# A change to a kernel

A Trainium2 kernel in raw Bass. Each change is traced through the code before it is run; then its result is given, and at the end why.

## The inputs

The reference program's inputs, by name, type and shape:

~~~text
x: float32 [3125, 32]
src: int32 [53125]
dst: int32 [53125]
edge_attr_32: float32 [53125, 32]
edge_attr_4: float32 [53125, 4]
L0_gnn_W1: float32 [32, 64]
L0_gnn_b1: float32 [64]
L0_gnn_W2: float32 [64, 256]
L0_gnn_b2: float32 [256]
L0_gnn_si_w0: float32 [8, 8]
L0_gnn_si_w1: float32 [8, 8]
L1_gnn_W1_l: float32 [32, 64]
L1_gnn_b1: float32 [64]
L1_gnn_W1_r: float32 [32, 64]
L1_gnn_W2_l: float32 [64, 32]
L1_gnn_b2: float32 [32]
L1_gnn_W2_r: float32 [64, 32]
~~~

## The kernel

This version passes the check below. Parts that the changes do not touch are left out, as marked.

~~~python
from contextlib import ExitStack
import numpy as np
import concourse.bass as bass
from concourse import mybir
from concourse.alu_op_type import AluOpType as ALU
F32 = mybir.dt.float32
I32 = mybir.dt.int32
I16 = mybir.dt.int16
BF16 = mybir.dt.bfloat16
F16 = mybir.dt.float16
U32 = mybir.dt.uint32
ACT = mybir.ActivationFunctionType
AX_X = mybir.AxisListType.X
NODES, EDGES, FEAT = 3125, 53125, 32
MUL = 8
HID0, HID1 = 64, 64
WCOLS = 4 * MUL * MUL
ALPHA, C110, SI_SCALE, EPS = 0.25, 1.0 / np.sqrt(3.0), 1.0 / np.sqrt(8.0), 1e-5
TILE = 125
BLOCKS = NODES // TILE
TILES = EDGES // TILE
GROUP = 5
GROUPS = TILES // GROUP
GEDGES = GROUP * TILE
WINDOW = 64
SHIFT = 6
BODY = 2
BODIES = GROUPS // BODY
USES = [(GROUPS + 1) // 2, GROUPS // 2]
PAIRS = GROUPS // 2
POOLED = PAIRS + 1
POOL_USES = [(POOLED + 1) // 2, POOLED // 2]
# ... lines 33 to 49 stand in the diff
    ident = np.eye(128, dtype=np.float32)
    iota = np.tile(np.arange(WINDOW, dtype=np.float32), (128, 1))
    fold = np.zeros((128, FEAT + 1), np.float32)
    fold[DEG, FEAT] = 1.0
    for o in range(MUL):
        fold[o, o] = fold[5 * MUL + o, o] = ALPHA
        for m in range(3):
# ... lines 57 to 63 stand in the diff
    ctx = ExitStack()
    with ctx:
        def sb(name, shape, dt=F32):
# ... lines 67 to 84 stand in the diff
        sage2_b = sb("sage2_b", [TILE, FEAT])
        src_all = sb("src_all", [TILE, TILES], U32)
        src_slot = [sb(f"src_slot{s}", [TILE, GROUP], U32) for s in range(2)]
        dst_raw = sb("dst_raw", [TILE, TILES], I32)
        dst_f = sb("dst_f", [TILE, TILES])
        dst_rel = sb("dst_rel", [TILE, TILES])
        dstg_raw = sb("dstg_raw", [GROUPS, GEDGES], I32)
        dstg_f = sb("dstg_f", [GROUPS, GEDGES])
        low_high = sb("low_high", [GROUPS, 3])
        diag = sb("diag", [GROUPS, 2, GROUPS])
        base0 = sb("base0", [128, 2, GROUPS])
        base = sb("base", [128, GROUPS])
        base_row = sb("base_row", [1, GROUPS], I32)
        span_f = sb("span_f", [1, 1])
        span_i = sb("span_i", [1, 1], I32)
        sh_all = sb("sh_all", [TILE, TILES, 4])
        shc_all = sb("shc_all", [TILE, TILES, 3])
        x = sb("x", [TILE, BLOCKS, FEAT])
        xc = sb("xc", [TILE, BLOCKS, FEAT])
        sq = sb("sq", [TILE, BLOCKS, FEAT])
# ... lines 105 to 116 stand in the diff
        dprod = sb("dprod", [TILE, GROUP, 3, MUL])
        z_av = [sb(f"z_av{s}", [TILE, GROUP, FEAT]) for s in range(2)]
# ... lines 119 to 125 stand in the diff
        src_b = sb("src_b", [TILE, TILES])
        key = sb("key", [TILE, TILES])
        inside = sb("inside", [TILE, TILES])
        pool_src = [sb(f"pool_src{s}", [TILE, GROUP], U32) for s in range(2)]
        pool_rows = [sb(f"pool_rows{s}", [TILE, GROUP, FEAT]) for s in range(2)]
        pool_hot = [sb(f"pool_hot{s}", [TILE, GROUP, WINDOW]) for s in range(2)]
        parts = sb("parts", [TILE, BLOCKS, 128], BF16)
        row_hot = sb("row_hot", [TILE, 2, GROUP, 128], BF16)
        column_hot = sb("column_hot", [TILE, 2, GROUP, COUNTS], BF16)
        counts = [sb(f"counts{s}", [128, COUNTS], F16) for s in range(2)]
        psum = ctx.enter_context(nc.psum_tensor("psum", [128, 8, BANK], F32))
        weights_ps = [psum[:TILE, 0:5, :].rearrange("p k n -> p (k n)")[:, s * GROUP * WCOLS:(s + 1) * GROUP * WCOLS]
                      .rearrange("p (t n) -> p t n", t=GROUP) for s in range(2)]
# ... lines 139 to 145 stand in the diff
        graph_in = sem("graph_in")
# ... lines 147 to 153 stand in the diff
        diag_summed = sem("diag_summed")
        var_ready = [sem(f"var_ready{k}") for k in range(2)]
        std_ready = [sem(f"std_ready{k}") for k in range(2)]
        h_ready = [sem(f"h_ready{k}") for k in range(2)]
        table_in = [sem(f"table_in{ph}") for ph in range(3)]
        h_turned = [sem(f"h_turned{k}") for k in range(2)]
# ... lines 160 to 168 stand in the diff
        y_ready = sem("y_ready")
        agg_turned = sem("agg_turned")
        out_ready = sem("out_ready")
        out_stored = sem("out_stored")
# ... lines 173 to 181 left out
        added = [sem(f"added{ph}") for ph in range(3)]
# ... lines 183 to 199 left out
        def passes(eng):
            eng.wait_ge(span_ready, 1)
            span = eng.value_load(span_i[0:1, 0:1], min_val=0, max_val=NODES - 1)
            return eng.snap((span >> SHIFT) + 1, min_val=1, max_val=(NODES - 1) // WINDOW + 1)
        def group_of(n0, u, i):
            return i, n0 + i, i % 2, u[i % 2] + i // 2, i >= 1, i >= 2
        def over_groups(eng, n_pass, lead, step, tail, begin=None):
            with eng.Fori(0, n_pass) as j:
                if begin is not None:
                    begin(j)
                n0 = eng.snap(j * GROUPS)
                u = [eng.snap(j * USES[s]) for s in range(2)]
                at = lambda i: (lambda k: group_of(n0, u, i + k) if 0 <= i + k < GROUPS else None)
                lead(at(0))
                for s in range(2):
                    step(at(s))
# ... lines 216 to 221 left out
                step(at(GROUPS - 1))
                tail(at(GROUPS), j)
        def nothing(group):
            pass
        def over_pairs(eng, n_pass, lead, step, tail, begin=None):
            with eng.Fori(0, n_pass) as j:
                if begin is not None:
                    begin(j)
                n0, c0, p0 = eng.snap(j * GROUPS), eng.snap(j * PAIRS), eng.snap(j * POOLED)
                u = [eng.snap(j * POOL_USES[s]) for s in range(2)]
                at = lambda m: (lambda k: (m + k, n0 + 2 * (m + k), c0 + (m + k), p0 + (m + k), (m + k) % 2,
                                           u[(m + k) % 2] + (m + k) // 2, m + k >= 1, m + k >= 2)
                                if m + k >= 0 else None)
                lead(at(0))
                for s in range(2):
                    step(at(s))
# ... lines 238 to 242 left out
                                             2 + s + k >= 1, 2 + s + k >= 2))
                tail(at(PAIRS), j)
        def of_block(t, b):
            return t[:, b:b + (TILE - 1) * BLOCKS + 1:BLOCKS]
# ... lines 247 to 264 stand in the diff
                i, n, s, use, _, third = group(0)
                if third:
                    sp.wait_ge(hid_summed, n - 1)
                sp.dma_start(ef[s][0:FEAT, :], ef_t_in[:, bass.ds(i * GEDGES, GEDGES)]).then_inc(ef_in[s], 16)
# ... lines 269 to 278 stand in the diff
                pool.wait_ge(src_copied, n + 1)
                if third:
                    pool.wait_ge(d_read, n - 1)
                    pool.wait_ge(factors_ready, n - 1)
                pool.wait_ge(table_in[0], 16)
                pool.nop(nofuse=True)
                for t in range(GROUP):
                    pool.indirect_dma_start(
                        out=gath[s][:, t, :], out_offset=None, in_=tables[0],
                        in_offset=bass.IndirectOffsetOnAxis(ap=src_slot[s][:, t:t + 1], axis=0),
                    ).then_inc(gathered[s], 16)
            def end(group, j):
                pool.wait_ge(added[0], (j + 1) * GROUPS)
            over_groups(pool, n_pass, nothing, gather, end)
            for ph in (1, 2):
                def gather_rows(pair, ph=ph):
# ... lines 295 to 298 left out
                    pool.wait_ge(table_in[ph], 16)
                    pool.nop(nofuse=True)
                    for t in range(GROUP):
                        pool.indirect_dma_start(
                            out=pool_rows[s][:, t, :], out_offset=None, in_=tables[ph],
                            in_offset=bass.IndirectOffsetOnAxis(ap=pool_src[s][:, t:t + 1], axis=0),
# ... lines 305 to 307 left out
                def end(pair, j, ph=ph):
                    gather_rows(pair(0))
                    pool.wait_ge(added[ph], (j + 1) * GROUPS)
# ... lines 311 to 316 stand in the diff
            act.dma_start(w2[0:HID0 + 1, :], w2_in).then_inc(par_in, 16)
            act.dma_start(sage1[:, :], sage1_in).then_inc(par_in, 16)
# ... lines 319 to 345 stand in the diff
                    act.wait_ge(gathered[s], use * (16 * GROUP))
                nc.scalar.copy(src_slot[s][:, :], src_all[:, bass.ds(i * GROUP, GROUP)]).then_inc(src_copied, 1)
            def relu(group):
# ... lines 349 to 352 left out
                for a, z, ps in hid_ps:
                    last = nc.scalar.activation(hid[s][0:HID0, a:z], ps, ACT.Relu, bias=b1[:, 0:1])
                last.then_inc(hid_ready, 1)
            def distances(to, i):
                for t in range(GROUP):
                    last = nc.scalar.activation(to[:, t, :], iota[:TILE, :], ACT.Abs,
                                                bias=dst_rel[:, bass.ds(i * GROUP + t, 1)])
                return last
            def one_hot(to, of):
                return nc.scalar.activation(to, of, ACT.Relu, bias=1.0, scale=-1.0)
            def group_one_hot(group):
# ... lines 364 to 370 left out
                one_hot(hot[s][:, :, :], distance[s][:, :, :]).then_inc(hot_ready, 1)
            def factors(group):
# ... lines 373 to 376 left out
                for t in range(GROUP):
                    nc.scalar.activation(z_av[s][:, t, :], gath[s][:, t, :], ACT.Copy,
                                         scale=sh_all[:, bass.ds(i * GROUP + t, 1), 0])
                nc.scalar.copy(z_sd[s][:, :, 0, :], gath[s][:, :, 0:MUL]).then_inc(factors_ready, 1)
# ... lines 381 to 392 left out
            def end(group, j):
                factors(group(-1))
                group_one_hot(group(-1))
# ... lines 396 to 403 stand in the diff
                    if third:
                        act.wait_ge(pool_in[ph - 1][s], use * (16 * GROUP))
                    nc.scalar.copy(pool_src[s][:, :], src_all[:, bass.ds(2 * m * GROUP, GROUP)]
# ... lines 407 to 416 left out
                def copy_counts(pair, ph=ph):
# ... lines 418 to 422 left out
                    nc.scalar.copy(counts[s][:, 0:first], psum[:, 4 * s, 0:first])
                    nc.scalar.copy(counts[s][:, first:].rearrange("p (k n) -> p k n", k=3),
                                   psum[:, 4 * s + 1:4 * s + 4, 0:rest]).then_inc(counts_ready[ph - 1], 1)
# ... lines 426 to 434 left out
                def end(pair, j, ph=ph):
                    copy_counts(pair(-1))
                    pool_one_hot(pair(0))
# ... lines 438 to 446 stand in the diff
                    act.wait_ge(y_ready, 1)
                    act.dma_start(tables[2].rearrange("(p b) f -> p b f", b=BLOCKS), h[:, :, :]).then_inc(table_in[2], 16)
            act.wait_ge(out_ready, 1)
            act.dma_start(out.rearrange("(p b) f -> p b f", b=BLOCKS), h[:, :, :]).then_inc(out_stored, 16)
        @block.tensor
        def _(pe):
            pe.wait_ge(diag_ready, 1)
            nc.tensor.matmul(psum[:, 7, 0:2 * GROUPS], ones[0:GROUPS, :], diag[:, :, :], start=True,
                             stop=True).then_inc(diag_summed, 1)
            def turn_h(k):
                pe.wait_ge(h_ready[k], 1)
# ... lines 458 to 464 stand in the diff
            pe.wait_ge(filled, 1)
            pe.wait_ge(h_t_ready[0], 1)
            for ph in range(3):
                def hidden(group):
# ... lines 469 to 472 left out
                    for a, z, ps in hid_ps:
                        last = nc.tensor.matmul(ps, w1[:, :], ef[s][:, a:z], start=True, stop=True)
                    last.then_inc(hid_summed, 1)
                def weights(group):
# ... lines 477 to 480 left out
                    for t in sorted(range(GROUP), key=lambda t: t == SHARED[s]):
                        if t == SHARED[s] and second:
                            pe.wait_ge(weights_read, n)
                        last = nc.tensor.matmul(weights_ps[s][:, t, :], hid[s][:, t * TILE:(t + 1) * TILE], w2[:, :],
                                                start=True, stop=True)
                    last.then_inc(weights_ready, 1)
                def window(group):
                    i, n, s, use, second, third = group
                    pe.wait_ge(msg_ready, n + 1)
                    pe.wait_ge(hot_ready, n + 1)
# ... lines 491 to 497 stand in the diff
                    pe.wait_ge(added[ph], (j + 1) * GROUPS)
                if ph == 0:
                    def ahead(group):
# ... lines 501 to 509 left out
                    with pe.Fori(0, n_pass) as j:
                        n0 = pe.snap(j * GROUPS)
                        u = [pe.snap(j * USES[s]) for s in range(2)]
                        at = lambda i: (lambda k: group_of(n0, u, i + k) if 0 <= i + k < GROUPS else None)
                        lead(at(0))
                        ahead(at(0))
# ... lines 516 to 518 left out
                                ahead(lambda k, s=s: (None, n + (s + k), (s + k) % 2,
                                                      u[(s + k) % 2] + b + (s + k) // 2, 2 + s + k >= 1, 2 + s + k >= 2))
                        ahead(at(GROUPS - 2))
# ... lines 522 to 540 stand in the diff
                        pe.wait_ge(edges_hot[ph - 1], counted * GROUP + (t + 1))
                        if t == 0 and third:
                            pe.wait_ge(added[ph], n - 2)
                        for k, (a, z) in enumerate(zip(COUNT_CUTS, COUNT_CUTS[1:])):
                            last = nc.tensor.matmul(psum[:, 4 * s + k, 0:z - a], row_hot[:, s, t, :],
                                                    column_hot[:, s, t, a:z], start=(t == 0), stop=(t == GROUP - 1))
                        last.then_inc(tile_counted[ph - 1], 1)
                    def counted_window(pair, ph=ph):
                        m, n, counted, _, s, _, _, _ = pair
                        pe.wait_ge(counts_ready[ph - 1], counted + 1)
                        for b in range(BLOCKS):
                            last = nc.tensor.matmul(counted_ps[s], parts[:, b, :],
                                                    counts[s][:TILE, b * WINDOW:(b + 1) * WINDOW],
                                                    start=(b == 0), stop=(b == BLOCKS - 1))
                        last.then_inc(summed[ph], 1)
                    def pooled_window(pair, ph=ph):
# ... lines 557 to 559 left out
                        for t in range(GROUP):
                            last = nc.tensor.matmul(pooled_ps[s], pool_rows[s][:, t, :], pool_hot[s][:, t, :],
                                                    start=(t == 0), stop=(t == GROUP - 1))
                        last.then_inc(summed[ph], 1)
# ... lines 564 to 569 left out
                    def end_pairs(pair, j, ph=ph):
                        counted_window(pair(-1))
                        pooled_window(pair(-1))
                        pe.wait_ge(added[ph], pair(0)[1] - 2)
                        pooled_window(pair(0))
# ... lines 575 to 587 stand in the diff
                                                    of_block(h1_t, b), sage2[:, :], start=True, stop=True)
                        last.then_inc(y_summed, 1)
                        pe.wait_ge(y_ready, 1)
# ... lines 591 to 597 stand in the diff
        def _(dve):
            vec = nc.vector
            steps = [0]
            def done(ins):
# ... lines 602 to 646 stand in the diff
                done(vec.reciprocal(stat[:, 3, :], stat[:, 2, :]))
                done(vec.tensor_tensor(xc[:, :, :], xc[:, :, :], spread(stat[:, 3, :], FEAT), ALU.mult))
                if k == 0:
                    vec.tensor_scalar(h[:, :, 0:MUL], xc[:, :, 0:MUL], 0.0, None, ALU.max)
                    vec.tensor_scalar(h[:, :, MUL:FEAT].rearrange("p b (m i) -> p b m i", m=3),
                                      xc[:, :, MUL:FEAT].rearrange("p b (i m) -> p b m i", m=3), 0.0, None,
                                      ALU.max).then_inc(h_ready[k], 1)
                else:
                    vec.tensor_scalar(h[:, :, :], xc[:, :, :], 0.0, None, ALU.max).then_inc(h_ready[k], 1)
            def spread(a, n):
# ... lines 657 to 662 stand in the diff
                                  dst_f[:, :].rearrange("p (g t) -> p g t", t=GROUP), ALU.subtract)
                vec.tensor_copy(base_row[:, :], base[0:1, :]).then_inc(base_ready[ph], 1)
                dve.wait_ge(base_ready[ph], j * 2 + 1)
            def move_windows(ph, j):
                dve.wait_ge(added[ph], (j + 1) * GROUPS)
                vec.tensor_scalar(base[:, :], base[:, :], float(WINDOW), float(NODES), ALU.add,
                                  ALU.min).then_inc(base_ready[ph], 1)
                dve.wait_ge(base_ready[ph], j * 2 + 2)
            def add_window(ph, group, sums, behind=False):
                i, n, s, use, _, _ = group
                at = dve.value_load(base_row[0:1, bass.ds(i, 1)], min_val=0, max_val=NODES)
# ... lines 674 to 681 stand in the diff
                dve.wait_ge(gathered[s], (use + 1) * (16 * GROUP))
                vec.tensor_tensor(dprod[:, :, :, :], gath[s][:, :, MUL:FEAT].rearrange("p t (m i) -> p t m i", m=3),
                                  shc.unsqueeze(3).to_broadcast([TILE, GROUP, 3, MUL]), ALU.mult).then_inc(d_read, 1)
            def sum_factor_d(group):
                i, n, s, use, _, _ = group
                dve.wait_ge(d_read, n + 1)
                vec.tensor_reduce(z_sd[s][:, :, 1, :], dprod[:, :, :, :].rearrange("p t m i -> p t i m"), AX_X,
                                  ALU.add).then_inc(d_ready, 1)
            def products(group):
# ... lines 691 to 695 left out
                vec.tensor_tensor(prod[:, :, 0, :, :], w[:, :, 0:64].rearrange("p t (i o) -> p t i o", i=MUL),
                                  z_av[s][:, :, 0:MUL].unsqueeze(3).to_broadcast([TILE, GROUP, MUL, MUL]), ALU.mult)
                vec.tensor_tensor(
                    prod[:, :, 1:4, :, :].rearrange("p t m i o -> p t (m i) o"),
                    w[:, :, 64:128].rearrange("p t (m n) -> p t m n", m=1).to_broadcast([TILE, GROUP, 3, 64]),
                    z_av[s][:, :, MUL:FEAT].unsqueeze(3).to_broadcast([TILE, GROUP, 3 * MUL, MUL]), ALU.mult)
                vec.tensor_tensor(prod[:, :, 4:6, :, :].rearrange("p t c i o -> p t (c i) o"),
                                  w[:, :, 128:256].rearrange("p t (i o) -> p t i o", o=MUL),
                                  z_sd[s][:, :, :, :].rearrange("p t c i -> p t (c i)").unsqueeze(3)
                                  .to_broadcast([TILE, GROUP, 2 * MUL, MUL]), ALU.mult).then_inc(weights_read, 1)
            def sum_products(group):
# ... lines 707 to 710 left out
                vec.tensor_reduce(msg[s][:, :, 0:SUMS].rearrange("p t (c o) -> p t c o", c=UNITS),
                                  prod[:, :, :, :, :].rearrange("p t c i o -> p t c o i"), AX_X,
                                  ALU.add).then_inc(products_summed, 1)
            def times_sh1(group):
                i, n, s, use, _, _ = group
                dve.wait_ge(products_summed, n + 1)
                vec.tensor_tensor(msg[s][:, :, SUMS:SH_SUMS].rearrange("p t (m o) -> p t m o", m=3),
                                  msg[s][:, :, 4 * MUL:5 * MUL].unsqueeze(2).to_broadcast([TILE, GROUP, 3, MUL]),
                                  sh_all[:, bass.ds(i * GROUP, GROUP), 1:4].unsqueeze(3)
                                  .to_broadcast([TILE, GROUP, 3, MUL]), ALU.mult).then_inc(msg_ready, 1)
            def messages(group):
                sum_factor_d(group(0))
                if group(-2) is not None:
                    add_window(0, group(-2), acc)
# ... lines 725 to 730 left out
            for ph in range(3):
                sums = acc if ph == 0 else stack if ph == 1 else acc
                done(vec.tensor_copy(base[:, :], base0[:, 0, :]))
                if ph == 0:
# ... lines 735 to 738 left out
                    def end(group, j):
                        add_window(0, group(-2), acc)
                        times_sh1(group(-1))
# ... lines 742 to 747 stand in the diff
                    done(vec.tensor_scalar(src_p[:, :], src_p[:, :], ROUND, None, ALU.subtract))
# ... lines 749 to 756 stand in the diff
                    steps[0] += 1
                    last.then_inc(step_dve, 1)
                    dve.wait_ge(step_dve, steps[0])
                    layernorm_relu(1)
                    vec.reciprocal(inv[:, :], degree[:, :]).then_inc(inv_ready, 1)
                else:
                    high, mid, low = (parts[:, :, k * FEAT:(k + 1) * FEAT] for k in range(PARTS))
                    done(vec.tensor_copy(high, h[:, :, :]))
                    done(vec.tensor_tensor(xc[:, :, :], h[:, :, :], high, ALU.subtract))
                    done(vec.tensor_copy(mid, xc[:, :, :]))
                    vec.tensor_tensor(low, xc[:, :, :], mid, ALU.subtract).then_inc(parts_ready[ph - 1], 1)
                    def add_pair_window(pair, pooled, ph=ph, sums=sums):
                        m, n, _, _, s, _, second, _ = pair
                        at = dve.value_load(base_row[0:1, bass.ds(2 * m + (1 - pooled), 1)], min_val=0, max_val=NODES)
                        dve.wait_ge(summed[ph], n + (1 + pooled))
# ... lines 772 to 778 stand in the diff
                        for t in range(GROUP):
                            if third:
                                dve.wait_ge(tile_counted[ph - 1], counted * GROUP + (t + 1 - 2 * GROUP))
                            e = (2 * m + 1) * GROUP + t
                            vec.tensor_scalar(row_hot[:, s, t, 0:TILE], columns[:TILE, 0:TILE],
                                              src_p[:, bass.ds(e, 1)], None, ALU.is_equal)
                            vec.tensor_scalar(column_hot[:, s, t, :], columns[:TILE, :],
                                              key[:, bass.ds(e, 1)], None, ALU.is_equal).then_inc(edges_hot[ph - 1], 1)
# ... lines 787 to 789 left out
                    def begin(j, ph=ph):
# ... lines 791 to 794 left out
                        vec.tensor_scalar(inside[:, :], dst_rel[:, :], -float(WINDOW), None, ALU.is_gt)
                        key_done(vec.tensor_tensor(key[:, :], src_b[:, :], dst_rel[:, :], ALU.subtract), 1)
                        key_done(vec.tensor_tensor(key[:, :], key[:, :], inside[:, :], ALU.mult), 2)
                        key_done(vec.tensor_scalar(inside[:, :], dst_rel[:, :], 0.0, None, ALU.is_le), 3)
                        key_done(vec.tensor_tensor(key[:, :], key[:, :], inside[:, :], ALU.mult), 4)
                        key_done(vec.tensor_scalar(key[:, :], key[:, :], -1.0, None, ALU.add), 5)
                    def end(pair, j, ph=ph):
# ... lines 802 to 804 left out
                        last_at = dve.value_load(base_row[0:1, GROUPS - 1:GROUPS], min_val=0, max_val=NODES)
                        dve.wait_ge(summed[ph], (j + 1) * GROUPS)
                        dve.wait_ge(added[ph], pair(0)[1])
                        to = sums[0:FEAT, bass.ds(last_at, WINDOW)]
# ... lines 809 to 819 stand in the diff
                            y = psum[:TILE, k, 0:(z - a) * 2 * FEAT].rearrange("p (b f) -> p b f", f=2 * FEAT)
                            vec.tensor_copy(h[:, a:z, :], y[:, :, 0:FEAT])
                            last = vec.tensor_tensor(x[:, a:z, :], x[:, a:z, :], y[:, :, FEAT:2 * FEAT], ALU.add)
                        done(last)
                        vec.tensor_tensor(x[:, :, :], x[:, :, :],
                                          sage2_b[:, :].unsqueeze(1).to_broadcast([TILE, BLOCKS, FEAT]),
                                          ALU.add).then_inc(y_ready, 1)
                    else:
# ... lines 828 to 836 stand in the diff
    from concourse.bass_utils import run_bass_kernel_spmd as _run
    a = {k: np.asarray(v) for k, v in inputs.items()}
    order = [0, 2, 1, 3]
    w2 = np.concatenate([a["L0_gnn_W2"], a["L0_gnn_b2"][None]], axis=0).reshape(HID0 + 1, 4, MUL * MUL)[:, order]
    laid = {
# ... lines 842 to 844 left out
        "dst_groups": a["dst"].reshape(GROUPS, GEDGES),
        "ef_t": a["edge_attr_32"].T,
        "sh": a["edge_attr_4"].reshape(TILES, TILE, 4).transpose(1, 0, 2),
        "w1": a["L0_gnn_W1"], "b1": a["L0_gnn_b1"].reshape(HID0, 1), "w2": w2.reshape(HID0 + 1, WCOLS),
        "si0": a["L0_gnn_si_w0"], "si1": a["L0_gnn_si_w1"],
        "sage1": np.concatenate([a["L1_gnn_W1_l"]] * PARTS + [a["L1_gnn_W1_r"]], axis=0),
        "sage1_b": a["L1_gnn_b1"].reshape(HID1, 1),
        "sage2": np.concatenate([a["L1_gnn_W2_l"], a["L1_gnn_W2_r"]], axis=1),
        "sage2_b": a["L1_gnn_b2"].reshape(1, FEAT),
        "const": constants(),
        "columns": np.arange(COUNTS, dtype=np.int16).reshape(1, COUNTS),
# ... lines 856 to 858 left out
    for name, v in laid.items():
        v = np.ascontiguousarray(v)
        arrays[f"in_{name}_dram"] = v
        args.append(nc.dram_tensor(f"in_{name}_dram", v.shape, mybir.dt.from_np(v.dtype), kind="ExternalInput").ap())
    args.append(nc.dram_tensor("out_dram", (NODES, FEAT), F32, kind="ExternalOutput").ap())
# ... lines 864 to 866 left out
~~~

## The check

Each version is built for the chip and then run in the instruction-level simulator with its race detector on. The run must end, and the outputs must be finite and agree with the reference within bounds. A version can fail by a data race, a semaphore race, a deadlock, NaN or inf, wrong values, a read of memory that it has not written, or a refusal by the build. The simulator fills memory that was never written with NaN and refuses most reads of bytes that still belong to an earlier tile.

## Change 1, to the kernel above

~~~diff
--- before.py
+++ after.py
@@ -33,17 +33,17 @@
 COUNTS = BLOCKS * WINDOW
 COUNT_CUTS = [0, 7 * WINDOW, 13 * WINDOW, 19 * WINDOW, COUNTS]
 PARTS = 3
-SUM_ROWS = PARTS * FEAT
 ROUND = float(3 << 22)
 assert BLOCKS * TILE == NODES and TILES * TILE == EDGES and GROUPS * GROUP == TILES
 assert GROUPS == BODIES * BODY + 1 and PAIRS % 2 == 0 and WINDOW == 1 << SHIFT
 UNITS = 6
 SUMS = UNITS * MUL
 SH_SUMS = SUMS + 3 * MUL
-DEG = 96
+DEG = SH_SUMS
+ROWS = PARTS * FEAT
 ACC = NODES + WINDOW
 OUT0 = FEAT + 1
-OUT0_BLOCKS = 15
+OUT0_BLOCKS = 13
 CHUNK = 500
 BANK = 512
 def constants():
@@ -57,7 +57,7 @@
             fold[(1 + m) * MUL + o, MUL + 3 * o + m] = ALPHA
             fold[SUMS + m * MUL + o, MUL + 3 * o + m] = ALPHA
     parts_sum = np.zeros((128, FEAT), np.float32)
-    parts_sum[:SUM_ROWS] = np.tile(np.eye(FEAT, dtype=np.float32), (PARTS, 1))
+    parts_sum[:ROWS] = np.tile(np.eye(FEAT, dtype=np.float32), (PARTS, 1))
     return np.concatenate([ident, iota, fold, parts_sum], axis=1)
 def gnn(nc, x_in, src_in, dst_tiles_in, dst_groups_in, ef_t_in, sh_in, w1_in, b1_in, w2_in, si0_in, si1_in,
         sage1_in, sage1_b_in, sage2_in, sage2_b_in, const_in, columns_in, out):
@@ -67,18 +67,20 @@
             return ctx.enter_context(nc.sbuf_tensor(name, shape, dt))
         def sem(name):
             return ctx.enter_context(nc.semaphore(name))
+        inv_row = nc.dram_tensor("inv_row", (1, NODES), F32, kind="Internal").ap()
         tables = [nc.dram_tensor(f"table{ph}", (NODES, FEAT), F32, kind="Internal").ap() for ph in range(3)]
         const = sb("const", [128, 128 + WINDOW + OUT0 + FEAT])
         ident, iota = const[:, 0:128], const[:, 128:128 + WINDOW]
         fold = const[:, 128 + WINDOW:128 + WINDOW + OUT0]
-        parts_sum = const[0:SUM_ROWS, 128 + WINDOW + OUT0:]
+        parts_sum = const[0:ROWS, 128 + WINDOW + OUT0:]
         columns = sb("columns", [128, COUNTS], I16)
         ones = sb("ones", [128, 128])
         eps = sb("eps", [128, 1])
+        eps_root = sb("eps_root", [128, 1])
         w1 = sb("w1", [128, HID0])
         b1 = sb("b1", [HID0, 1])
         w2 = sb("w2", [128, WCOLS])
-        si = sb("si", [FEAT, FEAT])
+        si = fold[ROWS:128, 0:FEAT]
         sage1 = sb("sage1", [128, HID1])
         sage1_b = sb("sage1_b", [HID1, 1])
         sage2 = sb("sage2", [HID1, 2 * FEAT])
@@ -105,12 +107,11 @@
         h = sb("h", [TILE, BLOCKS, FEAT])
         stat = sb("stat", [TILE, 4, BLOCKS])
         acc = sb("acc", [128, ACC])
-        h_t = sb("h_t", [HID1, NODES])
-        h1_t = h_t
+        h1_t = sb("h1_t", [HID1, NODES])
         stack = sb("stack", [128, ACC])
         degree = sb("degree", [TILE, BLOCKS])
         inv = sb("inv", [TILE, BLOCKS])
-        inv_deg = sb("inv_deg", [SUM_ROWS, NODES])
+        inv_deg = sb("inv_deg", [ROWS, NODES])
         gath = [sb(f"gath{s}", [TILE, GROUP, FEAT]) for s in range(2)]
         ef = [sb(f"ef{s}", [128, GEDGES]) for s in range(2)]
         hid = [sb(f"hid{s}", [128, GEDGES]) for s in range(2)]
@@ -119,7 +120,7 @@
         z_sd = [sb(f"z_sd{s}", [TILE, GROUP, 2, MUL]) for s in range(2)]
         distance = [sb(f"distance{s}", [TILE, GROUP, WINDOW]) for s in range(2)]
         prod = sb("prod", [TILE, GROUP, UNITS, MUL, MUL])
-        msg = [sb(f"msg{s}", [TILE, GROUP, 128]) for s in range(2)]
+        msg = [sb(f"msg{s}", [TILE, GROUP, ROWS]) for s in range(2)]
         hot = [sb(f"hot{s}", [TILE, GROUP, WINDOW]) for s in range(2)]
         src_f = sb("src_f", [TILE, TILES])
         src_p = sb("src_p", [TILE, TILES])
@@ -139,7 +140,7 @@
         SHARED = [GROUP - 1, 0]
         FIRST = (GROUP - 1) * TILE
         hid_ps = [(0, FIRST, psum[:HID0, 5, 0:FIRST]), (FIRST, GEDGES, psum[:HID0, 6, 0:TILE])]
-        window_ps = [psum[:, 7, 0:WINDOW]] * 2
+        window_ps = psum[0:ROWS, 7, 0:WINDOW]
         counted_ps = [psum[:, 4 * s, 0:WINDOW] for s in range(2)]
         pooled_ps = [psum[:FEAT, 4 * s + 1, 0:WINDOW] for s in range(2)]
         const_in_s = sem("const_in_s")
@@ -147,7 +148,8 @@
         x_in_s = sem("x_in_s")
         par_in = sem("par_in")
         filled = sem("filled")
-        si_zeroed = sem("si_zeroed")
+        groups_in = sem("groups_in")
+        eps_ready = sem("eps_ready")
         zeroed = sem("zeroed")
         span_ready = sem("span_ready")
         diag_ready = sem("diag_ready")
@@ -160,9 +162,9 @@
         h_t_ready = [sem(f"h_t_ready{k}") for k in range(2)]
         out0_summed = sem("out0_summed")
         inv_ready = sem("inv_ready")
-        inv_turned = sem("inv_turned")
-        inv_deg_ready = sem("inv_deg_ready")
-        mean_ready = [sem(f"mean_ready{k}") for k in range(2)]
+        inv_stored = sem("inv_stored")
+        inv_deg_in = sem("inv_deg_in")
+        mean_ready = sem("mean_ready")
         sage1_summed = sem("sage1_summed")
         h1_ready = sem("h1_ready")
         y_summed = sem("y_summed")
@@ -247,18 +249,18 @@
         block = ctx.enter_context(nc.Block())
         @block.sync
         def _(sp):
+            sp.dma_start(x[:, :, :], x_in.rearrange("(p b) f -> p b f", b=BLOCKS)).then_inc(x_in_s, 16)
+            sp.dma_start(dstg_raw[:, :], dst_groups_in).then_inc(groups_in, 16)
             sp.dma_start(const[:, :], const_in).then_inc(const_in_s, 16)
-            sp.dma_start(dstg_raw[:, :], dst_groups_in).then_inc(graph_in, 16)
-            sp.dma_start(x[:, :, :], x_in.rearrange("(p b) f -> p b f", b=BLOCKS)).then_inc(x_in_s, 16)
+            sp.dma_start(src_all[:, :], src_in.bitcast(U32)).then_inc(graph_in, 16)
             sp.dma_start(dst_raw[:, :], dst_tiles_in).then_inc(graph_in, 16)
-            sp.dma_start(src_all[:, :], src_in.bitcast(U32)).then_inc(graph_in, 16)
             sp.dma_start(sh_all[:, :, :], sh_in).then_inc(graph_in, 16)
-            sp.dma_start(columns[:, :], columns_in.broadcast_to([128, COUNTS])).then_inc(par_in, 16)
-            sp.wait_ge(si_zeroed, 1)
+            sp.wait_ge(const_in_s, 16)
             sp.dma_start(si[0:MUL, 0:MUL], si0_in).then_inc(par_in, 16)
             for m in range(3):
                 sp.dma_start(si[MUL * (m + 1):MUL * (m + 2), MUL + m:MUL + m + 3 * MUL - 2:3], si1_in,
                              allow_slow_non_contiguous=True).then_inc(par_in, 16)
+            sp.dma_start(columns[:, :], columns_in.broadcast_to([128, COUNTS])).then_inc(par_in, 16)
             n_pass = passes(sp)
             sp.wait_ge(zeroed, 1)
             def load_edges(group):
@@ -269,10 +271,25 @@
             def end(group, j):
                 sp.wait_ge(added[0], (j + 1) * GROUPS)
             over_groups(sp, n_pass, nothing, load_edges, end)
+            sp.wait_ge(inv_ready, 1)
+            sp.dma_start(inv_row.rearrange("o (p b) -> (o p) b", b=BLOCKS), inv[:, :]).then_inc(inv_stored, 16)
+            sp.wait_ge(inv_stored, 16)
+            sp.wait_ge(table_in[1], 16)
+            sp.dma_start(inv_deg[:, :], inv_row.broadcast_to([ROWS, NODES])).then_inc(inv_deg_in, 16)
             sp.wait_ge(out_stored, 16)
         @block.gpsimd
         def _(pool):
-            nc.gpsimd.memset(si[:, :], 0.0).then_inc(si_zeroed, 1)
+            gps = nc.gpsimd
+            gps.memset(eps[:, :], EPS).then_inc(eps_ready, 1)
+            gps.memset(w1[:, :], 0.0)
+            gps.memset(ef[0][:, :], 0.0)
+            gps.memset(ef[1][:, :], 0.0)
+            gps.memset(w2[:, :], 0.0).then_inc(zeroed, 1)
+            gps.memset(ones[:, :], 1.0)
+            for s in range(2):
+                gps.memset(msg[s][:, :, DEG:ROWS], 1.0)
+                gps.memset(hid[s][:, :], 1.0)
+            gps.memset(acc[:, :], 0.0).then_inc(filled, 1)
             n_pass = passes(pool)
             def gather(group):
                 i, n, s, use, _, third = group(0)
@@ -311,6 +328,8 @@
                 over_pairs(pool, n_pass, nothing, step, end)
         @block.scalar
         def _(act):
+            act.wait_ge(eps_ready, 1)
+            nc.scalar.activation(eps_root[:, :], eps[:, :], ACT.Sqrt)
             act.wait_ge(zeroed, 1)
             act.dma_start(w1[0:FEAT, :], w1_in).then_inc(par_in, 16)
             act.dma_start(b1[:, :], b1_in).then_inc(par_in, 16)
@@ -319,27 +338,25 @@
             act.dma_start(sage1_b[:, :], sage1_b_in).then_inc(par_in, 16)
             act.dma_start(sage2[:, :], sage2_in).then_inc(par_in, 16)
             act.dma_start(sage2_b[:, :], sage2_b_in.broadcast_to([TILE, FEAT])).then_inc(par_in, 16)
-            act.wait_ge(filled, 1)
-            def turned_out(to):
-                rows = to.shape[0]
-                to = to.rearrange("f (p b) -> f b p", b=BLOCKS)
-                for c in range(0, BLOCKS, 4):
-                    w = min(4, BLOCKS - c)
-                    last = nc.scalar.copy(to[:, c:c + w, :],
-                                          psum[:rows, c // 4, 0:w * TILE].rearrange("f (b p) -> f b p", b=w))
-                return last
             def std_and_table(k):
                 act.wait_ge(var_ready[k], 1)
                 nc.scalar.activation(stat[:, 2, :], stat[:, 1, :], ACT.Sqrt, bias=eps[:TILE, :],
                                      scale=1.0 / FEAT).then_inc(std_ready[k], 1)
                 act.wait_ge(h_ready[k], 1)
                 act.dma_start(tables[k].rearrange("(p b) f -> p b f", b=BLOCKS), h[:, :, :]).then_inc(table_in[k], 16)
-                act.wait_ge(h_turned[k], 1)
-                turned_out(h_t[0:FEAT, :] if k == 0 else stack[SUM_ROWS:128, 0:NODES]).then_inc(h_t_ready[k], 1)
+                if k == 0:
+                    act.wait_ge(filled, 1)
+                to = (acc, stack)[k][ROWS:128, 0:NODES].rearrange("f (p b) -> f b p", b=BLOCKS)
+                for c in range(0, BLOCKS, 4):
+                    w = min(4, BLOCKS - c)
+                    act.wait_ge(h_turned[k], c // 4 + 1)
+                    last = nc.scalar.copy(to[:, c:c + w, :],
+                                          psum[:FEAT, c // 4, 0:w * TILE].rearrange("f (b p) -> f b p", b=w))
+                last.then_inc(h_t_ready[k], 1)
             std_and_table(0)
             n_pass = passes(act)
             act.wait_ge(par_in, 16 * 12)
-            act.wait_ge(graph_in, 64)
+            act.wait_ge(graph_in, 48)
             def copy_src(group):
                 i, n, s, use, _, third = group
                 if third:
@@ -396,8 +413,6 @@
                 act.wait_ge(added[0], (j + 1) * GROUPS)
             over_groups(act, n_pass, lead, ahead, end, begin)
             std_and_table(1)
-            act.wait_ge(inv_turned, 1)
-            turned_out(inv_deg[:, :]).then_inc(inv_deg_ready, 1)
             for ph in (1, 2):
                 def copy_pool_src(pair, ph=ph):
                     m, n, _, pooled, s, use, _, third = pair
@@ -438,9 +453,9 @@
                     act.wait_ge(added[ph], (j + 1) * GROUPS)
                 over_pairs(act, n_pass, lead, step, end, begin)
                 if ph == 1:
-                    act.wait_ge(sage1_summed, 1)
                     for k, a in enumerate(range(0, NODES, CHUNK)):
                         w = min(CHUNK, NODES - a)
+                        act.wait_ge(sage1_summed, k + 1)
                         last = nc.scalar.activation(h1_t[:, a:a + w], psum[:HID1, k, 0:w], ACT.Relu,
                                                     bias=sage1_b[:, 0:1])
                     last.then_inc(h1_ready, 1)
@@ -458,7 +473,8 @@
                 for b in range(BLOCKS):
                     last = nc.tensor.transpose(psum[:FEAT, b // 4, (b % 4) * TILE:(b % 4 + 1) * TILE], h[:, b, :],
                                                ident[:TILE, :TILE])
-                last.then_inc(h_turned[k], 1)
+                    if b % 4 == 3 or b == BLOCKS - 1:
+                        last.then_inc(h_turned[k], 1)
             turn_h(0)
             n_pass = passes(pe)
             pe.wait_ge(par_in, 16 * 12)
@@ -491,7 +507,7 @@
                     if second:
                         pe.wait_ge(added[0], n)
                     for t in range(GROUP):
-                        last = nc.tensor.matmul(window_ps[s], msg[s][:, t, :], hot[s][:, t, :],
+                        last = nc.tensor.matmul(window_ps, msg[s][:, t, :], hot[s][:, t, :],
                                                 start=(t == 0), stop=(t == GROUP - 1))
                     last.then_inc(summed[0], 1)
                 def end(group, j, ph=ph):
@@ -522,19 +538,13 @@
                         ahead(at(GROUPS - 1))
                         end(None, j)
                     for b in range(BLOCKS):
-                        to = psum[:TILE, b // OUT0_BLOCKS, (b % OUT0_BLOCKS) * OUT0:(b % OUT0_BLOCKS + 1) * OUT0]
-                        nc.tensor.matmul(to, of_block(acc, b), fold, start=True, stop=False)
-                        last = nc.tensor.matmul(to[:, 0:FEAT], of_block(h_t[0:FEAT, :], b), si[:, :], start=False, stop=True)
-                    last.then_inc(out0_summed, 1)
+                        last = nc.tensor.matmul(psum[:TILE, b // OUT0_BLOCKS, (b % OUT0_BLOCKS) * OUT0:
+                                                     (b % OUT0_BLOCKS + 1) * OUT0],
+                                                of_block(acc, b), fold, start=True, stop=True)
+                        if b in (OUT0_BLOCKS - 1, BLOCKS - 1):
+                            last.then_inc(out0_summed, 1)
                     turn_h(1)
                     pe.wait_ge(h_t_ready[1], 1)
-                    pe.wait_ge(inv_ready, 1)
-                    for b in range(BLOCKS):
-                        last = nc.tensor.matmul(psum[:SUM_ROWS, b // 4, (b % 4) * TILE:(b % 4 + 1) * TILE],
-                                                inv[:, b:b + 1].to_broadcast([TILE, SUM_ROWS]), ident[:TILE, :TILE],
-                                                start=True, stop=True)
-                    last.then_inc(inv_turned, 1)
-                    pe.wait_ge(inv_deg_ready, 1)
                 else:
                     def count_tile(pair, t, ph=ph):
                         m, n, counted, _, s, _, _, third = pair
@@ -575,13 +585,12 @@
                         pe.wait_ge(added[ph], (j + 1) * GROUPS)
                     pe.wait_ge(parts_ready[ph - 1], 1)
                     over_pairs(pe, n_pass, nothing, step, end_pairs)
-                    pe.wait_ge(mean_ready[ph - 1], 1)
                     if ph == 1:
                         for k, a in enumerate(range(0, NODES, CHUNK)):
                             w = min(CHUNK, NODES - a)
-                            last = nc.tensor.matmul(psum[:HID1, k, 0:w], sage1[:, :], stack[:, a:a + w], start=True,
-                                                    stop=True)
-                        last.then_inc(sage1_summed, 1)
+                            pe.wait_ge(mean_ready, k + 1)
+                            nc.tensor.matmul(psum[:HID1, k, 0:w], sage1[:, :], stack[:, a:a + w], start=True,
+                                             stop=True).then_inc(sage1_summed, 1)
                         pe.wait_ge(h1_ready, 1)
                         for b in range(BLOCKS):
                             last = nc.tensor.matmul(psum[:TILE, b // 8, (b % 8) * 2 * FEAT:(b % 8 + 1) * 2 * FEAT],
@@ -591,7 +600,7 @@
                     else:
                         for b in range(BLOCKS):
                             last = nc.tensor.matmul(psum[:TILE, b // 16, (b % 16) * FEAT:(b % 16 + 1) * FEAT],
-                                                    of_block(acc[0:SUM_ROWS, :], b), parts_sum, start=True,
+                                                    of_block(acc[0:ROWS, :], b), parts_sum, start=True,
                                                     stop=True)
                         last.then_inc(agg_turned, 1)
         @block.vector
@@ -602,45 +611,10 @@
                 steps[0] += 1
                 ins.then_inc(step_dve, 1)
                 dve.wait_ge(step_dve, steps[0])
-            vec.memset(w1[:, :], 0.0)
-            for s in range(2):
-                vec.memset(ef[s][:, :], 0.0)
-            vec.memset(w2[:, :], 0.0).then_inc(zeroed, 1)
-            vec.memset(eps[:, :], EPS)
-            vec.memset(ones[:, :], 1.0)
-            vec.memset(acc[:, :], 0.0)
-            vec.memset(stack[0:SUM_ROWS, :], 0.0)
-            vec.memset(parts[:, :, SUM_ROWS:128], 0.0)
-            vec.memset(row_hot[:, :, :, TILE:128], 0.0)
-            for s in range(2):
-                vec.memset(msg[s][:, :, SH_SUMS:DEG], 0.0)
-                vec.memset(msg[s][:, :, DEG:128], 1.0)
-                done(vec.memset(hid[s][HID0:128, :], 0.0))
-                last = vec.memset(hid[s][HID0:HID0 + 1, :], 1.0)
-            last.then_inc(filled, 1)
-            dve.wait_ge(const_in_s, 16)
-            dve.wait_ge(const_in_s, 16)
-            dve.wait_ge(graph_in, 64)
-            done(vec.tensor_copy(dstg_f[:, :], dstg_raw[:, :]))
-            vec.tensor_reduce(low_high[:, 0:1], dstg_f[:, :], AX_X, ALU.min)
-            done(vec.tensor_reduce(low_high[:, 1:2], dstg_f[:, :], AX_X, ALU.max))
-            done(vec.tensor_tensor(low_high[:, 2:3], low_high[:, 1:2], low_high[:, 0:1], ALU.subtract))
-            vec.tensor_scalar(diag[:, 0, :], ident[:GROUPS, :GROUPS], low_high[:, 0:1], None, ALU.mult)
-            vec.tensor_scalar(diag[:, 1, :], ident[:GROUPS, :GROUPS], low_high[:, 2:3], None,
-                              ALU.mult).then_inc(diag_ready, 1)
-            dve.wait_ge(diag_summed, 1)
-            done(vec.tensor_copy(base0[:, :, :], psum[:, 7, 0:2 * GROUPS].rearrange("p (k g) -> p k g", k=2)))
-            done(vec.tensor_reduce(span_f[:, :], base0[0:1, 1, :], AX_X, ALU.max))
-            vec.tensor_copy(span_i[:, :], span_f[:, :]).then_inc(span_ready, 1)
-            vec.tensor_copy(dst_f[:, :], dst_raw[:, :])
-            vec.tensor_scalar(shc_all[:, :, :], sh_all[:, :, 1:4], float(C110), None, ALU.mult)
-            dve.wait_ge(par_in, 16 * 12)
-            done(vec.tensor_scalar(si[:, :], si[:, :], float(SI_SCALE), None, ALU.mult))
             def layernorm_relu(k):
                 done(vec.tensor_reduce(stat[:, 0, :], x[:, :, :], AX_X, ALU.add))
                 done(vec.tensor_scalar(stat[:, 0, :], stat[:, 0, :], 1.0 / FEAT, None, ALU.mult))
-                done(vec.tensor_tensor(xc[:, :, :], x[:, :, :], stat[:, 0, :].broadcast_to_dim(FEAT)
-                                       if False else spread(stat[:, 0, :], FEAT), ALU.subtract))
+                done(vec.tensor_tensor(xc[:, :, :], x[:, :, :], spread(stat[:, 0, :], FEAT), ALU.subtract))
                 done(vec.tensor_tensor(sq[:, :, :], xc[:, :, :], xc[:, :, :], ALU.mult))
                 vec.tensor_reduce(stat[:, 1, :], sq[:, :, :], AX_X, ALU.add).then_inc(var_ready[k], 1)
                 dve.wait_ge(std_ready[k], 1)
@@ -657,6 +631,25 @@
                 return a.unsqueeze(2).to_broadcast([a.shape[0], a.shape[1], n])
             dve.wait_ge(x_in_s, 16)
             layernorm_relu(0)
+            dve.wait_ge(const_in_s, 16)
+            dve.wait_ge(groups_in, 16)
+            done(vec.tensor_copy(dstg_f[:, :], dstg_raw[:, :]))
+            vec.tensor_reduce(low_high[:, 0:1], dstg_f[:, :], AX_X, ALU.min)
+            done(vec.tensor_reduce(low_high[:, 1:2], dstg_f[:, :], AX_X, ALU.max))
+            done(vec.tensor_tensor(low_high[:, 2:3], low_high[:, 1:2], low_high[:, 0:1], ALU.subtract))
+            vec.tensor_scalar(diag[:, 0, :], ident[:GROUPS, :GROUPS], low_high[:, 0:1], None, ALU.mult)
+            vec.tensor_scalar(diag[:, 1, :], ident[:GROUPS, :GROUPS], low_high[:, 2:3], None,
+                              ALU.mult).then_inc(diag_ready, 1)
+            dve.wait_ge(diag_summed, 1)
+            done(vec.tensor_copy(base0[:, :, :], psum[:, 7, 0:2 * GROUPS].rearrange("p (k g) -> p k g", k=2)))
+            done(vec.tensor_reduce(span_f[:, :], base0[0:1, 1, :], AX_X, ALU.max))
+            vec.tensor_copy(span_i[:, :], span_f[:, :]).then_inc(span_ready, 1)
+            dve.wait_ge(graph_in, 48)
+            vec.tensor_copy(dst_f[:, :], dst_raw[:, :])
+            vec.tensor_scalar(shc_all[:, :, :], sh_all[:, :, 1:4], float(C110), None, ALU.mult)
+            dve.wait_ge(par_in, 16 * 12)
+            done(vec.tensor_scalar(si[:, :], si[:, :], float(SI_SCALE), None, ALU.mult))
+            dve.wait_ge(filled, 1)
             n_pass = passes(dve)
             def place_windows(ph, j):
                 vec.tensor_tensor(dst_rel[:, :].rearrange("p (g t) -> p g t", t=GROUP), spread(base[:TILE, :], GROUP),
@@ -674,8 +667,8 @@
                 dve.wait_ge(summed[ph], n + 1)
                 if behind:
                     dve.wait_ge(added[ph], n)
-                to = sums[:, bass.ds(at, WINDOW)]
-                vec.tensor_tensor(to, to, window_ps[s], ALU.add).then_inc(added[ph], 1)
+                to = sums[0:ROWS, bass.ds(at, WINDOW)]
+                vec.tensor_tensor(to, to, window_ps, ALU.add).then_inc(added[ph], 1)
             def factor_d(group):
                 i, n, s, use, _, _ = group
                 shc = shc_all[:, bass.ds(i * GROUP, GROUP), :]
@@ -742,6 +735,9 @@
                         add_window(0, group(-1), acc, behind=True)
                         move_windows(0, j)
                     over_groups(dve, n_pass, lead, messages, end, begin)
+                    vec.memset(stack[0:ROWS, :], 0.0)
+                    vec.memset(parts[:, :, ROWS:128], 0.0)
+                    vec.memset(row_hot[:, :, :, TILE:128], 0.0)
                     done(vec.tensor_copy(src_f[:, :], src_all[:, :].bitcast(I32)))
                     done(vec.tensor_scalar(src_p[:, :], src_f[:, :], 1.0 / BLOCKS, 0.5 / BLOCKS - 0.5, ALU.mult, ALU.add))
                     done(vec.tensor_scalar(src_p[:, :], src_p[:, :], ROUND, None, ALU.add))
@@ -749,8 +745,8 @@
                     done(vec.tensor_scalar(src_b[:, :], src_p[:, :], -float(BLOCKS), None, ALU.mult))
                     done(vec.tensor_tensor(src_b[:, :], src_f[:, :], src_b[:, :], ALU.add))
                     done(vec.tensor_scalar(src_b[:, :], src_b[:, :], float(WINDOW), 1.0, ALU.mult, ALU.add))
-                    dve.wait_ge(out0_summed, 1)
                     for k, (a, z) in enumerate(((0, OUT0_BLOCKS), (OUT0_BLOCKS, BLOCKS))):
+                        dve.wait_ge(out0_summed, k + 1)
                         got = psum[:TILE, k, 0:(z - a) * OUT0].rearrange("p (b f) -> p b f", f=OUT0)
                         last = vec.tensor_tensor(x[:, a:z, :], x[:, a:z, :], got[:, :, 0:FEAT], ALU.add)
                         vec.tensor_scalar(degree[:, a:z], got[:, :, FEAT], 1.0, None, ALU.max)
@@ -772,7 +768,7 @@
                         if second or pooled:
                             dve.wait_ge(added[ph], n + pooled)
                         to, window = (sums[0:FEAT, bass.ds(at, WINDOW)], pooled_ps[s]) if pooled else (
-                            sums[0:SUM_ROWS, bass.ds(at, WINDOW)], counted_ps[s][0:SUM_ROWS, :])
+                            sums[0:ROWS, bass.ds(at, WINDOW)], counted_ps[s][0:ROWS, :])
                         vec.tensor_tensor(to, to, window, ALU.add).then_inc(added[ph], 1)
                     def step(pair, ph=ph):
                         m, n, counted, _, s, _, _, third = pair(0)
@@ -809,11 +805,13 @@
                         vec.tensor_tensor(to, to, pooled_ps[PAIRS % 2], ALU.add).then_inc(added[ph], 1)
                         move_windows(ph, j)
                     over_pairs(dve, n_pass, nothing, step, end, begin)
-                    dve.wait_ge(inv_deg_ready, 1)
-                    vec.tensor_tensor(sums[0:SUM_ROWS, 0:NODES], sums[0:SUM_ROWS, 0:NODES], inv_deg[:, :],
-                                      ALU.mult).then_inc(mean_ready[ph - 1], 1)
                     if ph == 1:
-                        vec.memset(acc[0:SUM_ROWS, :], 0.0)
+                        dve.wait_ge(inv_deg_in, 16)
+                        for a in range(0, NODES, CHUNK):
+                            z = min(a + CHUNK, NODES)
+                            vec.tensor_tensor(stack[0:ROWS, a:z], stack[0:ROWS, a:z], inv_deg[:, a:z],
+                                              ALU.mult).then_inc(mean_ready, 1)
+                        vec.memset(acc[0:ROWS, :], 0.0)
                         dve.wait_ge(y_summed, 1)
                         for k, a in enumerate(range(0, BLOCKS, 8)):
                             z = min(a + 8, BLOCKS)
@@ -828,9 +826,9 @@
                         dve.wait_ge(agg_turned, 1)
                         dve.wait_ge(table_in[2], 16)
                         for k, (a, z) in enumerate(((0, 16), (16, BLOCKS))):
-                            last = vec.tensor_tensor(h[:, a:z, :], x[:, a:z, :],
-                                                     psum[:TILE, k, 0:(z - a) * FEAT].rearrange(
-                                                         "p (b f) -> p b f", f=FEAT), ALU.add)
+                            done(vec.tensor_tensor(h[:, a:z, :], psum[:TILE, k, 0:(z - a) * FEAT].rearrange(
+                                "p (b f) -> p b f", f=FEAT), spread(inv[:, a:z], FEAT), ALU.mult))
+                            last = vec.tensor_tensor(h[:, a:z, :], x[:, a:z, :], h[:, a:z, :], ALU.add)
                         last.then_inc(out_ready, 1)
 def kernel(**inputs):
     import concourse.bacc as _bacc
~~~

### Trace

1. The diff, hunk by hunk.
   - Constants: `DEG` 96 to 72; `SUM_ROWS` becomes `ROWS` = 96; `OUT0_BLOCKS` 15 to 13.
   - Buffers: new DRAM `inv_row`; new `eps_root`; `si` becomes `fold[96:128, 0:32]`; `h_t` goes and `h1_t` gets its own [64, 3125]; `msg` narrows to 96 columns; `window_ps` becomes `psum[0:96, 7, 0:64]`.
   - Semaphores: `groups_in`, `eps_ready`, `inv_stored`, `inv_deg_in` are new; `mean_ready` becomes one; `si_zeroed`, `inv_turned`, `inv_deg_ready` go.
   - Sync: loads reordered, `si` waits on `const_in_s`, `inv` goes through DRAM into `inv_deg`.
   - GpSimd: takes the memsets of `eps`, `w1`, `ef`, `w2`, `ones`, `msg`, `hid`, `acc`.
   - Scalar: early Sqrt; the transposed `h` is copied out per bank into `acc` or `stack` rows 96 to 127; `sage1_summed` is awaited per chunk.
   - Tensor: `h_turned` per bank, one `out0` matmul per block, the `inv` turn removed, `mean_ready` per chunk.
   - Vector: startup memsets removed, layernorm first, later memsets of `stack`, `parts`, `row_hot`; means only in phase 1, phase 2 scales by `inv`.

2. Folding `si` into `fold`. `constants()` writes fold rows only up to 48 + 16 + 7 = 71, plus row 72 column 32. Rows 96 to 127 arrive as zeros, and `sp.wait_ge(const_in_s, 16)` precedes the `si` loads. In the product, acc rows 0 to 71 are messages, row 72 gives the degree, rows 73 to 95 meet zeros, and rows 96 to 127 carry `h`. Could the scaling by `SI_SCALE` race the loads? `dve.wait_ge(par_in, 16 * 12)` precedes it: seven Scalar loads and five Sync loads make 12. The PE reaches `fold` after `added[0]` counts, which Vector raises after the scaling. This closes.

3. Widths. `msg` columns 0:48 come from `sum_products`, 48:72 from `times_sh1`, and 72:96 from the 1.0 memset. The matmul output is 96 partitions from 0, matching `sums[0:ROWS, ...]`. The out0 banks hold 13 × 33 = 429 and 12 × 33 = 396 values, both below 512. `out0_summed` rises at b = 12 and b = 24; Vector waits for 1 and then 2, so it reads bank 0 while the PE writes bank 1. No shared bank remains.

4. Per-bank transposes. `h_turned` rises at b = 3, 7, 11, 15, 19, 23, 24: seven times. Scalar waits c // 4 + 1 for c = 0, 4, ..., 24, ending at 7. While it reads bank 0 the PE is in bank 1 or later. `acc` rows 96 to 127 are written after `filled`, and Vector adds only rows 0 to 95. Closed.

5. Startup cycle. Vector waits `std_ready[0]`; Scalar gives it after `eps_ready` and `zeroed`; GpSimd raises both without waiting on anything. Scalar waits `h_turned[0]`, the PE waits `diag_ready`, and Vector raises that after layernorm. `graph_in` now has three loads, 48. No cycle is present.

6. Which moved memsets are covered by a wait at their first reader? GpSimd's order is `eps` (`eps_ready`), `w1`, `ef`, `w2` (`zeroed`), then `ones`, `msg`, `hid`, `acc` (`filled`).
   - `eps`: Scalar does `act.wait_ge(eps_ready, 1)`.
   - `w1`, `w2`: Scalar waits `zeroed` before loading. `ef`: Sync waits `zeroed`.
   - `hid` and `acc`: Scalar waits `filled` inside `std_and_table(0)`.
   - `msg`: Vector has `dve.wait_ge(filled, 1)` before `passes(dve)`.
   - `ones`: its printed reader is the first PE instruction, `nc.tensor.matmul(psum[:, 7, 0:2 * GROUPS], ones[0:GROUPS, :], diag[:, :, :], ...)`. This one needs following.

7. The PE's path to `ones`. The block starts `pe.wait_ge(diag_ready, 1)` and the matmul follows directly; `pe.wait_ge(filled, 1)` comes only after `turn_h(0)` and `passes(pe)`. Before the change the same Vector queue wrote `ones` and later raised `diag_ready`, so the one wait sufficed. Now `diag_ready` comes from Vector and the writer is GpSimd. Does Vector learn of the `ones` memset before raising it? Its waits up to that point are `x_in_s`, `std_ready[0]`, `const_in_s`, `groups_in` and its own `step_dve`. The new `dve.wait_ge(filled, 1)` stands after `span_ready`, which itself needs `diag_summed` from this very matmul.

8. Is there an indirect order through `std_ready[0]`? Scalar raises it after `act.wait_ge(zeroed, 1)`. `zeroed` is attached to the `w2` memset, and `gps.memset(ones[:, :], 1.0)` is the next instruction after it. That chain covers `eps`, `w1`, `ef` and `w2` and stops one short of `ones`. Scalar's `filled` wait comes after `std_ready[0]` and after `h_ready[0]`, and nothing from Scalar beyond that reaches the PE before the matmul. The three DMA semaphores rise from Sync loads issued with no wait on GpSimd. So nothing orders the GpSimd write of `ones[0:85, :]` before the PE read. The Trainium skill's architecture overview states that the engines run in parallel and synchronize only through semaphores.

9. Would elapsed time hide it? Layernorm and the loads probably take longer than the short memset of 128 columns, so the values may well be right. That is timing, not an order; a detector that follows semaphores has no edge between the two accesses.

10. Remaining places. `inv_row`: Sync waits `inv_ready`, stores, waits `inv_stored` 16, then loads `inv_deg`; Vector waits `inv_deg_in` 16. Means: chunks of 500 give seven `mean_ready` increments, the PE waits k + 1, and Scalar reads bank k behind `sage1_summed`. The last Vector add to `stack` is ordered by `dve.wait_ge(added[ph], (j + 1) * GROUPS)` in `move_windows`. In phase 2 the removed `mean_ready` wait is replaced by `pe.wait_ge(added[ph], (j + 1) * GROUPS)` in `end_pairs`. The final `h` product waits `table_in[2]`, and `done` separates it from the add. `hid` rows 65 to 127 are now 1.0 but meet zero rows of `w2`. In space, `h1_t` replaces the equal-sized `h_t`, and `msg` shrinks. All of these close.

11. Weighing. One fault stands: the GpSimd memset of `ones` and the first PE matmul are unordered on every schedule, since the last covered instruction is the `w2` memset just before it. It is met at the start, ahead of any pass. Wrong values or NaN are unlikely given the time Vector spends first, and no deadlock or refusal appears. The forecast is a data race on `ones`; the remaining doubt is whether the detector judges by semaphore order or by observed overlap.

Verdict before the run: it fails with a data race (chance of passing: 14 in 100).

### Result

The version failed with a data race.

~~~text
RaceCondition: Single-core race (core 0)
READ(ones) without proper synchronization with prior op WRITE(ones) which is Pool instruction #10, but this READ is only synchronized with Pool instructions through #9.
Prior Instruction I-141 :  PL Memset out=[dt.float32@ones_set:[[128, 128], [1, 128]]] mode=Const constant=1065353216 
Current Instruction I-1463 :  PE Matmult wait:S[diag_ready]>=1 out=[dt.float32@psum_set+3584:[[4096, 128], [1, 170]]] in=[dt.float32@diag_set:[[170, 85], [1, 170]], dt.float32@ones_set:[[128, 85], [1, 128]]] start_tensor_calc=True stop_tensor_calc=True tile_size=(128, 128) tile_position=(0, 0)  update:S[diag_summed]++1
~~~

## Trying a fix

Steps 7 and 8 found this: Pool #10 is the `ones` memset, I-141, and the PE matmul I-1463, waiting on `diag_ready`, is ordered only through #9, the `w2` memset carrying `zeroed`. Writing `ones` before `w2` puts it under the existing chain without another wait.

~~~diff
--- before.py
+++ after.py
@@ -285,6 +285,6 @@
             gps.memset(ef[0][:, :], 0.0)
             gps.memset(ef[1][:, :], 0.0)
+            gps.memset(ones[:, :], 1.0)
             gps.memset(w2[:, :], 0.0).then_inc(zeroed, 1)
-            gps.memset(ones[:, :], 1.0)
             for s in range(2):
                 gps.memset(msg[s][:, :, DEG:ROWS], 1.0)
~~~

`zeroed` now follows the `ones` memset; Scalar waits for it before `std_ready[0]`, Vector waits for that before `diag_ready`, and the PE waits for that. The message's bound of #9 shows that the detector follows this chain. No count, size or value changes, and GpSimd still waits on nothing there, so no cycle arises. The remaining risk is a later fault hidden by the early stop, in the per-bank handoffs or left-out lines. Chance of passing: 85 in 100.

The patched version passed the check.

The pass confirms that the chain through `zeroed`, `std_ready[0]` and `diag_ready` covers the `ones` memset once that memset stands before the one of `w2`; the patched version was not run on a chip. The patch cures the fault and keeps the change. Scalar and Sync, waiting for `zeroed`, now also wait for `ones`. With the memset in this place, a direct `pe.wait_ge(zeroed, 1)` before the matmul would make the order independent of Vector's instruction order.

## Why change 1 failed

The deciding rule is the Trainium skill's architecture overview: engines run in parallel and synchronize only through semaphores. Before the change, Vector itself wrote `ones`, completed later `done` waits and then raised `diag_ready`, so the PE's one wait sufficed.

The order is missing on a chip too: nothing guarantees that the memset has finished when the PE reads `ones`. The failing version was not run on a chip.

The trace in hindsight. No fault was missed. Steps 7 and 8 decided it: they took the one PE wait back through Vector and Scalar to `zeroed`. The count of 12 `par_in` loads, the three `graph_in` loads (48) and the seven `h_turned` increments all recount correctly. Step 9 rested on a guess about durations; the result settles the doubt of step 11, since the checker reports the missing order and not an observed wrong value. The trace named no second fault, and the patched version shows that the other places also satisfy this check.

To carry over. When a buffer's initialisation moves to another engine, check each later access by another engine or a DMA, the earliest first, for a semaphore chain that starts at the completion of that memset or of a later compute instruction of the same engine; a chain from the instruction before it does not cover it.
